# A change to a kernel

A Trainium2 kernel in Tile for eight cores. Each change is traced through the code before it is run; then its result is given, and at the end why.

## The inputs

From the reference program:

~~~python
kernel_name = 'mk_decoder_postln_d1_seqx_r8_18f8ac'
~~~

The reference program's inputs, by name, type and shape, before any split over the cores:

~~~text
x: bfloat16 [4, 256, 256]
ctx_1024: bfloat16 [4, 256, 128]
L0_attn_wq: bfloat16 [256, 256]
L0_attn_wk: bfloat16 [256, 256]
L0_attn_wv: bfloat16 [256, 256]
L0_attn_wo: bfloat16 [256, 256]
L0_attn_rel_pos: bfloat16 [127, 8]
L0_xattn_in_proj_w: bfloat16 [256, 128]
L0_xattn_conv_w: bfloat16 [256, 1, 4]
L0_xattn_conv_b: bfloat16 [256]
L0_xattn_x_proj_w: bfloat16 [40, 256]
L0_xattn_dt_proj_w: bfloat16 [256, 8]
L0_xattn_dt_proj_b: bfloat16 [256]
L0_xattn_A_log: bfloat16 [256, 16]
L0_xattn_D: bfloat16 [256]
L0_ffn_Wr: bfloat16 [256, 4]
L0_ffn_br: bfloat16 [4]
L0_ffn_Wg: bfloat16 [4, 256, 1024]
L0_ffn_Wu: bfloat16 [4, 256, 1024]
L0_ffn_Wd: bfloat16 [4, 1024, 256]
~~~

## The kernel

This version passes the check below.

~~~python
from contextlib import ExitStack
import concourse.bass as bass
import concourse.tile as tile
from concourse import mybir
from concourse.libnrt import get_dma_mask_from_physical
from concourse.replica_groups import get_cc_xor_peer_info
from concourse.libnrt import PhysicalAddress, logical_to_physical_core_id
F32 = mybir.dt.float32
BF = mybir.dt.bfloat16
F16 = mybir.dt.float16
U32 = mybir.dt.uint32
ACT = mybir.ActivationFunctionType
OP = mybir.AluOpType
AX = mybir.AxisListType
GROUP = [list(range(8))]
BATCH = ("core_a", "core_b")
RT8 = 8.0 ** 0.5
def input_shard_spec():
    return {
        "x": (BATCH, None, None),
        "ctx_1024": (BATCH, None, None),
        "L0_xattn_dt_proj_w": ("hbm", None),
        "L0_xattn_dt_proj_b": ("hbm",),
        "L0_xattn_A_log": ("hbm", None),
        "L0_xattn_D": ("hbm",),
    }
def bcast(ap, dim, n):
    a = [list(p) for p in ap.ap]
    a.insert(dim, [0, n])
    return bass.AP(ap.tensor, ap.offset, a)
def peer_of(arm):
    info = get_cc_xor_peer_info(arm.logical, 1, node_id_4=arm.node_id_4)
    return info.peer_pid, info.peer_routing_id, info.peer_dma_mask
def rank0_of(arm):
    src = logical_to_physical_core_id(arm.logical, arm.node_id_4)
    dst = logical_to_physical_core_id(arm.logical - arm.logical % 8, arm.node_id_4)
    pa = PhysicalAddress.from_phys(dst, node_id=arm.node_id_4)
    return pa.pnc, pa.rid, get_dma_mask_from_physical(src, dst)
def kernel(tc: tile.TileContext, ins: dict, outs: list) -> None:
    nc = tc.nc
    v, s, g, pe, sy = nc.vector, nc.scalar, nc.gpsimd, nc.tensor, nc.sync
    out = outs[0]
    I = {k.replace("L0_", ""): a for k, a in ins.items()}
    with (
        tc.tile_pool(name="cst", bufs=1) as P,
        tc.tile_pool(name="psS", bufs=4, space=bass.MemoryType.PSUM) as PS,
        tc.tile_pool(name="psM", bufs=3, space=bass.MemoryType.PSUM) as PM,
        tc.tile_pool(name="psY", bufs=1, space=bass.MemoryType.PSUM) as PY,
        tc.tile_pool(name="dr", bufs=1, space=bass.MemoryType.DRAM) as DR,
        ExitStack() as es,
    ):
        with tc.manual_schedule():
            ctxn = P.tile([128, 2, 128], BF, name="ctxn")
            ipn = P.tile([128, 2, 128], BF, name="ipn")
            xn = P.tile([128, 2, 256], BF, name="xn")
            cw = P.tile([128, 2, 4], BF, name="cw")
            cb = P.tile([128, 2, 1], BF, name="cb")
            xpn = P.tile([40, 2, 128], BF, name="xpn")
            relr = P.tile([127, 8], BF, name="relr")
            wn = {w: P.tile([128, 2, 256], BF, name="n" + w) for w in ("wq", "wk", "wv", "wo")}
            def load_w(eng, w):
                eng.dma_start(wn[w][:], I["attn_" + w][:, :].rearrange("(c p) i -> p c i", p=128))
            sy.dma_start(ctxn[:], I["ctx_1024"][0].rearrange("(c p) d -> p c d", p=128))
            s.dma_start(ipn[:], I["xattn_in_proj_w"][:, :].rearrange("(c p) d -> p c d", p=128))
            sy.dma_start(xn[:], I["x"][0].rearrange("(c p) d -> p c d", p=128))
            s.dma_start(cw[:], I["xattn_conv_w"][:, 0, :].rearrange("(c p) j -> p c j", p=128))
            load_w(sy, "wk")
            s.dma_start(cb[:], I["xattn_conv_b"][:].rearrange("(c p) -> p c", p=128).unsqueeze(2))
            load_w(sy, "wq")
            sy.dma_start(relr[:], I["attn_rel_pos"][:, :])
            sy.dma_start(xpn[:], I["xattn_x_proj_w"][:, :].rearrange("r (c p) -> r c p", p=128))
            load_w(sy, "wo")
            pid = sy.partition_id()
            own = sy.snap((pid % 2) * 128, min_val=0, max_val=128)
            oth = sy.snap(128 - own, min_val=0, max_val=128)
            wg = P.tile([128, 4, 2, 1024], BF, name="wg")
            wu = P.tile([128, 4, 2, 1024], BF, name="wu")
            wd = P.tile([128, 4, 8, 256], BF, name="wd")
            def load_e(e, which):
                if "g" in which:
                    sy.dma_start(wg[:, e], I["ffn_Wg"][e].rearrange("(c p) f -> p c f", p=128))
                if "u" in which:
                    sy.dma_start(wu[:, e], I["ffn_Wu"][e].rearrange("(c p) f -> p c f", p=128))
                if "d" in which:
                    sy.dma_start(wd[:, e], I["ffn_Wd"][e].rearrange("(c p) d -> p c d", p=128))
            ident = P.tile([128, 128], BF, name="ident")
            anti = P.tile([128, 128], BF, name="anti")
            clip = P.tile([128, 512], BF, name="clip")
            identf = P.tile([128, 128], F32, name="identf")
            warm = P.tile([128, 512], BF, name="warm")
            v.memset(ident[:], 0.0)
            v.memset(warm[:], 0.0)
            v.memset(anti[:], 0.0)
            v.memset(clip[:], 0.0)
            g.affine_select(out=ident[:], in_=ident[:], compare_op=OP.not_equal, fill=1.0, base=0,
                            pattern=[[-1, 128]], channel_multiplier=1)
            dtn = P.tile([128, 8], BF, name="dtn")
            g.dma_start(dtn[:], I["xattn_dt_proj_w"][:, :])
            par = P.tile([128, 2], BF, name="par")
            g.dma_start(par[:, 0:1], I["xattn_dt_proj_b"][:].unsqueeze(1))
            alog = P.tile([128, 16], BF, name="alog")
            g.dma_start(alog[:], I["xattn_A_log"][:, :])
            g.dma_start(par[:, 1:2], I["xattn_D"][:].unsqueeze(1))
            load_w(g, "wv")
            g.affine_select(out=clip[:], in_=clip[:], compare_op=OP.not_equal, fill=1.0, base=-192,
                            pattern=[[1, 512]], channel_multiplier=-1)
            g.affine_select(out=clip[:, 0:256], in_=clip[:, 0:256], compare_op=OP.is_gt, fill=1.0, base=-192,
                            pattern=[[1, 256]], channel_multiplier=1000)
            g.affine_select(out=clip[:, 256:512], in_=clip[:, 256:512], compare_op=OP.is_gt, fill=1.0, base=126062,
                            pattern=[[-1, 256]], channel_multiplier=-1000)
            g.affine_select(out=anti[:], in_=anti[:], compare_op=OP.not_equal, fill=1.0, base=-127,
                            pattern=[[1, 128]], channel_multiplier=1)
            wr = P.tile([128, 2, 4], BF, name="wr")
            brr = P.tile([1, 4], BF, name="brr")
            gp = g.partition_id()
            gh = g.snap(gp % 2, min_val=0, max_val=1)
            gown = g.snap(gh * 128, min_val=0, max_val=128)
            goth = g.snap(128 - gown, min_val=0, max_val=128)
            gr0 = g.snap(gh * 384, min_val=0, max_val=384)
            gr1 = g.snap(gh * 128 + 128, min_val=0, max_val=256)
            qsgn = P.tile([128, 1], F32, name="qsgn")
            ksgn = P.tile([128, 1], F32, name="ksgn")
            kone = P.tile([128, 1], F32, name="kone")
            ones = P.tile([1, 256], BF, name="ones")
            mhalf = P.tile([128, 1], F32, name="mhalf")
            iota4 = P.tile([128, 4], F32, name="iota4")
            Tq = P.tile([128, 2, 32, 4, 8], BF, name="Tq")
            Tk = P.tile([128, 2, 32, 4, 8], BF, name="Tk")
            VA = P.tile([128, 2, 32, 17], BF, name="VA")
            Mp = P.tile([128, 8, 4, 32], BF, name="Mp")
            lg = P.tile([128, 8], F32, name="lg")
            rx = P.tile([128, 128], F32, name="rx")
            every = P.tile([128, 8, 256], BF, name="every")
            v.memset(ones[:], 1.0)
            v.memset(mhalf[:], -0.5)
            for e in range(4):
                v.memset(iota4[:, e:e + 1], float(e))
            v.memset(lg[:], -3.0e38)
            v.memset(Tk[:, :, :, 3, :], 0.0)
            v.memset(Tq[:, :, :, 3, :], 0.0)
            v.memset(VA[:, :, :, 16:17], 1.0)
            v.memset(Mp[:], 0.0)
            vp = v.partition_id()
            vh = v.snap(vp % 2, min_val=0, max_val=1)
            vo = v.snap(1 - vh, min_val=0, max_val=1)
            def heat(n):
                pw_ = PM.tile([128, 512], F32, name="pheat", tag="m")
                for _ in range(n):
                    pe.matmul(pw_[:], lhsT=warm[:, 0:128], rhs=warm[:], start=True, stop=True)
            heat(5)
            v.tensor_copy(identf[:], ident[:])
            i4 = identf[:].rearrange("p (a r d) -> p a r d", a=4, r=4)
            v.tensor_reduce(out=qsgn[:], in_=i4[:, :, 1, :], axis=AX.XY, op=OP.add, negate=True)
            v.tensor_reduce(out=ksgn[:], in_=i4[:, :, 2, :], axis=AX.XY, op=OP.add, negate=True)
            v.tensor_reduce(out=kone[:], in_=i4[:, :, 3, 0:1], axis=AX.XY, op=OP.add)
            v.tensor_tensor(out=ksgn[:], in0=ksgn[:], in1=kone[:], op=OP.add)
            one1 = P.tile([1, 2], F32, name="one1")
            s.activation(one1[:, 0:1], mhalf[0:1], ACT.Tanh)
            pt = PM.tile([128, 4, 128], BF, name="pt", tag="m")
            for c in range(2):
                pe.transpose(pt[:, c], ctxn[:, c], ident[:])
            for c in range(2):
                pe.transpose(pt[:, 2 + c], ipn[:, c], ident[:])
            ctxT = P.tile([128, 4, 128], BF, name="ctxT")
            v.tensor_copy(ctxT[:], pt[:])
            xps = PM.tile([128, 2, 256], F32, name="xps", tag="m")
            for c in range(2):
                pe.matmul(xps[:, c], lhsT=ctxT[:, 2 + c], rhs=ctxT[:, 0:2].rearrange("p c l -> p (c l)"), start=True, stop=True)
            cwf = P.tile([128, 2, 5], F32, name="cwf")
            v.tensor_copy(cwf[:, :, 0:4], cw[:])
            v.tensor_copy(cwf[:, :, 4:5], cb[:])
            parf = P.tile([128, 2], F32, name="parf")
            g.tensor_scalar(out=parf[:, 0:1], in0=par[:, 0:1], scalar1=1.0, scalar2=1.0, op0=OP.mult, op1=OP.mult)
            g.tensor_scalar(out=parf[:, 1:2], in0=par[:, 1:2], scalar1=0.5, scalar2=1.0, op0=OP.mult, op1=OP.mult)
            px = PM.tile([128, 2, 2, 128], BF, name="px", tag="m")
            for c in range(2):
                for o in range(2):
                    pe.transpose(px[:, c, o], xn[:, o, c * 128:(c + 1) * 128], ident[:])
            xT = P.tile([128, 2, 2, 128], BF, name="xT")
            s.activation(xT[:], px[:], ACT.Copy)
            xTo = P.tile([128, 2, 128], BF, name="xTo")
            g.tensor_copy(xTo[:], xT[:, :, bass.ds(gh, 1), :].rearrange("p c a t -> p c (a t)"))
            xres = P.tile([128, 2, 128], BF, name="xres")
            xnf = xn[:].rearrange("p o d -> p (o d)")
            g.tensor_copy(xres[:, 0], xnf[:, bass.ds(gr0, 128)])
            g.tensor_copy(xres[:, 1], xnf[:, bass.ds(gr1, 128)])
            wT = {}
            def wtrans(w, eng):
                pw = PM.tile([128, 2, 256], BF, name="pw", tag="m")
                for c in range(2):
                    for o in range(2):
                        pe.transpose(pw[:, c, o * 128:(o + 1) * 128], wn[w][:, o, c * 128:(c + 1) * 128], ident[:])
                if w in ("wq", "wk"):
                    t = Tq if w == "wq" else Tk
                    for c in range(2):
                        s.activation(t[:, c, :, 0:3, :], bcast(pw[:, c].rearrange("p (h d) -> p h d", d=8), 2, 3), ACT.Copy)
                    wT[w] = t[:].rearrange("p c h r d -> p c (h r d)")
                else:
                    t = P.tile([128, 2, 256], BF, name="T" + w)
                    if eng is s:
                        s.activation(t[:], pw[:], ACT.Copy)
                    else:
                        eng.tensor_copy(t[:], pw[:])
                    wT[w] = t[:]
            QT = P.tile([128, 8, 128], BF, name="QT")
            KT = P.tile([128, 8, 256], BF, name="KT")
            QTn = P.tile([128, 8, 128], BF, name="QTn")
            hold = {}
            def qproj(half):
                pq = PM.tile([128, 4, 128], F32, name="pq", tag="m")
                for i in range(4):
                    t = half * 4 + i
                    for c in range(2):
                        pe.matmul(pq[:, i], lhsT=wT["wq"][:, c, t * 128:(t + 1) * 128], rhs=xTo[:, c], start=c == 0, stop=c == 1)
                qh = P.tile([128, 4, 128], BF, name="qh", tag="qh", bufs=2)
                s.activation(qh[:], pq[:], ACT.Copy)
                hold["q", half] = (qh, pq)
            def qlow(half):
                qh, pq = hold["q", half]
                sl = slice(half * 4, half * 4 + 4)
                v.scalar_tensor_tensor(out=QT[:, sl], in0=qh[:], scalar=qsgn[:], in1=pq[:], op0=OP.mult, op1=OP.add)
                g.tensor_scalar(out=QTn[:, sl], in0=QT[:, sl], scalar1=-1.0, scalar2=1.0, op0=OP.mult, op1=OP.mult)
            def kproj(i2):
                pk = PS.tile([128, 2, 256], F32, name="pk", tag="s")
                for i in range(2):
                    t = i2 * 2 + i
                    for c in range(2):
                        pe.matmul(pk[:, i], lhsT=wT["wk"][:, c, t * 128:(t + 1) * 128], rhs=xT[:, c].rearrange("p o t -> p (o t)"), start=c == 0, stop=c == 1)
                kh = P.tile([128, 2, 256], BF, name="kh", tag="kh", bufs=4)
                s.activation(kh[:], pk[:], ACT.Identity, bias=kone[:])
                hold["k", i2] = (kh, pk)
            def klow(i2):
                kh, pk = hold["k", i2]
                v.scalar_tensor_tensor(out=KT[:, i2 * 2:i2 * 2 + 2], in0=kh[:], scalar=ksgn[:], in1=pk[:], op0=OP.mult, op1=OP.add)
            xc = P.tile([128, 2, 256], F32, name="xc")
            th = P.tile([128, 2, 256], F32, name="th")
            u = P.tile([128, 2, 256], F32, name="u")
            def conv(c):
                v.tensor_scalar(out=xc[:, c], in0=xps[:, c], scalar1=cwf[:, c, 3:4], scalar2=cwf[:, c, 4:5], op0=OP.mult, op1=OP.add)
                for j in range(1, 4):
                    v.scalar_tensor_tensor(out=xc[:, c, j:], in0=xps[:, c, :256 - j], scalar=cwf[:, c, 3 - j:4 - j],
                                           in1=xc[:, c, j:], op0=OP.mult, op1=OP.add)
                s.activation(th[:, c], xc[:, c], ACT.Tanh, scale=0.5)
            def silu2(c):
                v.scalar_tensor_tensor(out=u[:, c], in0=th[:, c], scalar=1.0, in1=xc[:, c], op0=OP.add, op1=OP.mult)
            wtrans("wk", s)
            wtrans("wq", s)
            pxp = PM.tile([128, 2, 40], BF, name="pxp", tag="m")
            for c in range(2):
                pe.transpose(pxp[:, c], xpn[:, c], ident[0:40, 0:40])
            xpT = P.tile([128, 2, 40], F32, name="xpT")
            s.activation(xpT[:], pxp[:], ACT.Copy, scale=0.5)
            pdt = PM.tile([8, 128], BF, name="pdt", tag="m")
            pe.transpose(pdt[:], dtn[:], ident[:])
            dtT = P.tile([8, 128], F32, name="dtT")
            s.activation(dtT[:], pdt[:], ACT.Copy)
            conv(0)
            A = P.tile([128, 16], F32, name="A")
            s.activation(A[:], alog[:], ACT.Exp)
            An = P.tile([128, 16], F32, name="An")
            g.tensor_scalar(out=An[:], in0=A[:], scalar1=-1.0, scalar2=1.0, op0=OP.mult, op1=OP.mult)
            rsum = P.tile([127, 1], F32, name="rsum")
            v.tensor_reduce(out=rsum[:], in_=relr[:], axis=AX.X, op=OP.add)
            rsc = P.tile([127, 1], F32, name="rsc")
            v.tensor_scalar(out=rsc[:], in0=rsum[:], scalar1=RT8 / 8.0, scalar2=None, op0=OP.mult)
            rhl = P.tile([127, 2], BF, name="rhl")
            v.tensor_copy(rhl[:, 0:1], rsc[:])
            v.tensor_tensor(out=rhl[:, 1:2], in0=rsc[:], in1=rhl[:, 0:1], op=OP.subtract)
            kproj(0)
            pe_ = PM.tile([2, 512], F32, name="pe_", tag="m")
            pe.matmul(pe_[:], lhsT=rhl[:], rhs=clip[0:127, :], start=True, stop=True)
            ehl = P.tile([2, 512], BF, name="ehl")
            s.activation(ehl[:], pe_[:], ACT.Copy)
            kproj(1)
            conv(1)
            silu2(0)
            silu2(1)
            kproj(2)
            s.activation(one1[:, 1:2], mhalf[0:1], ACT.Softplus)
            klow(0)
            klow(1)
            pxd = PM.tile([40, 256], F32, name="pxd", tag="m")
            for c in range(2):
                pe.matmul(pxd[:], lhsT=xpT[:, c], rhs=u[:, c], start=c == 0, stop=c == 1)
            xds = P.tile([40, 256], F32, name="xds")
            v.tensor_copy(xds[:], pxd[:])
            kproj(3)
            pdl = PM.tile([128, 256], F32, name="pdl", tag="m")
            pe.matmul(pdl[:], lhsT=dtT[:], rhs=xds[0:8, :], start=True, stop=True)
            klow(2)
            qproj(0)
            dt = P.tile([128, 256], F32, name="dt")
            s.activation(dt[:], pdl[:], ACT.Softplus, bias=parf[:, 0:1])
            uo = P.tile([128, 256], F32, name="uo")
            g.tensor_copy(uo[:], u[:, bass.ds(gh, 1), :].rearrange("p a l -> p (a l)"))
            klow(3)
            qproj(1)
            qlow(0)
            dtu = P.tile([128, 256], F32, name="dtu")
            v.scalar_tensor_tensor(out=dtu[:], in0=dt[:], scalar=0.5, in1=uo[:], op0=OP.mult, op1=OP.mult)
            qlow(1)
            g.dma_start(wr[:], I["ffn_Wr"][:, :].rearrange("(c p) e -> p c e", p=128))
            g.dma_start(brr[:], I["ffn_br"][:].unsqueeze(0))
            wrf = P.tile([128, 2, 4], F32, name="wrf")
            g.memset(every[:], 0.0)
            cc = es.enter_context(tc.collective(replica_groups=GROUP, shared_outs=[rx[:], every[:]], sems=2))
            load_e(0, "g")
            load_e(0, "u")
            ebuf = DR.tile([2, 512], BF, name="ebuf")
            sy.dma_start(ebuf[:, :], ehl[:])
            bias = P.tile([128, 2, 256], BF, name="bias")
            eb = ebuf[:, :]
            sy.dma_start(bias[:], bass.AP(eb.tensor, eb.offset + oth, [[1, 128], [512, 2], [1, 256]]))
            bcd = DR.tile([32, 256], F32, name="bcd")
            sy.dma_start(bcd[:, :], xds[8:40, :])
            BC = []
            bd = bcd[:, :]
            def load_bc(n2):
                t = P.tile([128, 2, 2, 256], F32, name="BC", tag="BC", bufs=5)
                for x_ in range(2):
                    sy.dma_start(t[:, x_], bass.AP(bd.tensor, bd.offset + (x_ * 16 + n2 * 2) * 256, [[0, 128], [256, 2], [1, 256]]))
                BC.append(t)
            for n2 in range(8):
                load_bc(n2)
            load_e(0, "d")
            for e in range(1, 4):
                load_e(e, "gud")
            py = PY.tile([128, 256], F32, name="py", tag="y")
            mb = {}
            def m_dA(n2):
                dA = P.tile([128, 2, 256], F32, name="dA", tag="dA", bufs=3)
                g.memset(dA[:, :, 0:1], 0.0)
                for i in range(2):
                    n = n2 * 2 + i
                    s.activation(dA[:, i, 1:256], dt[:, 1:256], ACT.Exp, scale=An[:, n:n + 1])
                mb["dA", n2] = dA
            def m_dBu(n2):
                dBu = P.tile([128, 2, 256], F32, name="dBu", tag="dBu", bufs=3)
                g.tensor_tensor(out=dBu[:], in0=bcast(dtu[:], 1, 2), in1=BC[n2][:, 0], op=OP.mult)
                mb["dBu", n2] = dBu
            def m_scan(n2):
                H = P.tile([128, 2, 256], F32, name="H", tag="H", bufs=2)
                v.tensor_tensor_scan(out=H[:].rearrange("p n l -> p (n l)"), data0=mb["dA", n2][:].rearrange("p n l -> p (n l)"),
                                     data1=mb["dBu", n2][:].rearrange("p n l -> p (n l)"), initial=0.0, op0=OP.mult, op1=OP.add)
                mb["H", n2] = H
            def m_C(n2, eng):
                HC = P.tile([128, 2, 256], F32, name="HC", tag="HC", bufs=4)
                eng.tensor_tensor(out=HC[:], in0=mb["H", n2][:], in1=BC[n2][:, 1], op=OP.mult)
                mb["HC", n2] = HC
            def m_y(n2):
                for i in range(2):
                    n = n2 * 2 + i
                    pe.matmul(py[:], lhsT=identf[:], rhs=mb["HC", n2][:, i], start=n == 0, stop=n == 15)
            S1 = P.tile([128, 6, 4, 256], BF, name="S1")
            banks1 = []
            def pass1(t2):
                for j in range(4):
                    if t2 == 0:
                        ps = PS.tile([128, 2, 256], F32, name="ps", tag="s")
                        banks1.append(ps)
                        for hl in range(2):
                            pe.matmul(ps[:], lhsT=anti[:], rhs=bcast(bias[:, hl], 1, 2), start=hl == 0, stop=hl == 1)
                for i in range(2):
                    t = t2 * 2 + i
                    if t2:
                        for j in range(4):
                            pe.matmul(banks1[j][:, i], lhsT=QTn[32 * j:32 * j + 32, t - 2], rhs=KT[32 * j:32 * j + 32, t - 2], start=False, stop=True, skip_group_check=True)
                    for j in range(4):
                        pe.matmul(banks1[j][:, i], lhsT=QT[32 * j:32 * j + 32, t], rhs=KT[32 * j:32 * j + 32, t], start=False, stop=True, skip_group_check=True)
                for j in range(4):
                    if t2 < 3:
                        s.activation(S1[:, t2 * 2:t2 * 2 + 2, j], banks1[j][:], ACT.Copy)
            def maxdirect(t2):
                for j in range(4):
                    v.tensor_reduce(out=Mp[:, t2 * 2:t2 * 2 + 2, j, 24], in_=banks1[j][:], axis=AX.X, op=OP.max, negate=True)
            def maxtree(t0, t1):
                sl = slice(t0, t1)
                for w in (128, 64, 32, 16):
                    v.tensor_tensor(out=S1[:, sl, :, 0:w], in0=S1[:, sl, :, 0:w], in1=S1[:, sl, :, w:2 * w], op=OP.max)
                v.tensor_reduce(out=Mp[:, sl, :, 24], in_=S1[:, sl, :, 0:16], axis=AX.X, op=OP.max, negate=True)
            QM = P.tile([128, 8, 128], BF, name="QM")
            QMn = P.tile([128, 4, 128], BF, name="QMn")
            def addmax(half):
                pm = PM.tile([128, 4, 128], F32, name="pm", tag="m")
                for i in range(4):
                    t = half * 4 + i
                    pe.matmul(pm[:, i], lhsT=Mp[:, t].rearrange("p a b -> p (a b)"), rhs=ident[:], start=True, stop=True)
                sl = slice(half * 4, half * 4 + 4)
                v.tensor_tensor(out=QM[:, sl], in0=QT[:, sl], in1=pm[:], op=OP.add)
                if half == 0:
                    v.tensor_scalar(out=QMn[:], in0=QM[:, sl], scalar1=-1.0, scalar2=None, op0=OP.mult)
            PT = P.tile([128, 2, 2, 4, 4, 128], F16, name="PT")
            banks2 = {}
            def pass2(kc, th2):
                for j in range(4):
                    if th2 == 0:
                        ps = PS.tile([128, 4, 128], F32, name="ps2", tag="s")
                        banks2[j] = ps
                        for hl in range(2):
                            pe.matmul(ps[:], lhsT=bias[:, hl, kc * 128:(kc + 1) * 128], rhs=bcast(anti[:], 1, 4), start=hl == 0, stop=hl == 1)
                for i in range(4):
                    t = th2 * 4 + i
                    if th2:
                        for j in range(4):
                            pe.matmul(banks2[j][:, i], lhsT=KT[32 * j:32 * j + 32, t - 4, kc * 128:(kc + 1) * 128], rhs=QMn[32 * j:32 * j + 32, i],
                                      start=False, stop=True, skip_group_check=True)
                    for j in range(4):
                        pe.matmul(banks2[j][:, i], lhsT=KT[32 * j:32 * j + 32, t, kc * 128:(kc + 1) * 128], rhs=QM[32 * j:32 * j + 32, t],
                                  start=False, stop=True, skip_group_check=True)
                for j in range(4):
                    s.activation(PT[:, th2, kc, j], banks2[j][:], ACT.Exp, scale=1.0 / RT8)
            ctxs = P.tile([128, 2, 2, 16, 8], F32, name="ctxs")
            rec = P.tile([128, 32], F32, name="rec")
            cT = P.tile([128, 2, 2, 128], BF, name="cT")
            def pv_(th2):
                pctx = PM.tile([128, 16, 17], F32, name="pctx", tag="m")
                for i in range(4):
                    for j in range(4):
                        h = i * 4 + j
                        for kc in range(2):
                            pe.matmul(pctx[:, h], lhsT=PT[:, th2, kc, j, i], rhs=VA[:, kc, th2 * 16 + h], start=kc == 0, stop=kc == 1)
                hs = slice(th2 * 16, th2 * 16 + 16)
                v.reciprocal(rec[:, hs], pctx[:, :, 16])
                v.tensor_tensor(out=ctxs[:, th2].rearrange("p l h d -> p h l d"), in0=pctx[:, :, 0:16].rearrange("p h (l d) -> p h l d", d=8),
                                in1=bcast(bcast(rec[:, hs], 2, 2), 3, 8), op=OP.mult)
                pct = PM.tile([128, 128], F32, name="pct", tag="m")
                for hl in range(2):
                    pe.matmul(pct[:], lhsT=ctxs[:, th2, hl].rearrange("p h d -> p (h d)"), rhs=identf[:], start=hl == 0, stop=hl == 1)
                s.activation(cT[:, 0, th2], pct[:], ACT.Copy)
                v.tensor_tensor(out=cT[:, 1, th2], in0=pct[:], in1=cT[:, 0, th2], op=OP.subtract)
            def vproj():
                wtrans("wv", v)
                for o in range(2):
                    pv = PM.tile([128, 256], F32, name="pv", tag="m")
                    for c in range(2):
                        pe.matmul(pv[:], lhsT=xT[:, c, o], rhs=wT["wv"][:, c], start=c == 0, stop=c == 1)
                    pvh = pv[:].rearrange("p (h d) -> p h d", d=8)
                    v.tensor_copy(VA[:, o, :, 0:8], pvh)
                    v.tensor_tensor(out=VA[:, o, :, 8:16], in0=pvh, in1=VA[:, o, :, 0:8], op=OP.subtract)
            pass1(0)
            m_dBu(0)
            m_dBu(1)
            m_dA(0)
            m_dA(1)
            pass1(1)
            m_scan(0)
            m_C(0, g)
            m_scan(1)
            m_C(1, v)
            m_dBu(2)
            m_dA(2)
            pass1(2)
            maxtree(0, 4)
            m_y(0)
            m_scan(2)
            m_dBu(3)
            m_dA(3)
            addmax(0)
            pass1(3)
            m_y(1)
            m_scan(3)
            m_C(2, g)
            m_dA(4)
            maxdirect(3)
            pass2(0, 0)
            m_C(3, v)
            m_dBu(4)
            maxtree(4, 6)
            addmax(1)
            m_y(2)
            m_dBu(5)
            m_dA(5)
            m_scan(4)
            m_C(4, g)
            pass2(0, 1)
            m_y(3)
            m_dBu(6)
            m_dA(6)
            m_scan(5)
            m_C(5, v)
            vproj()
            m_y(4)
            pass2(1, 0)
            m_dBu(7)
            m_dA(7)
            m_scan(6)
            m_C(6, v)
            m_y(5)
            wtrans("wo", v)
            woT = P.tile([128, 2, 256], BF, name="woT")
            pass2(1, 1)
            g.tensor_copy(woT[:, :, 0:128], wT["wo"][:, :, bass.ds(gown, 128)])
            g.tensor_copy(woT[:, :, 128:256], wT["wo"][:, :, bass.ds(goth, 128)])
            m_scan(7)
            m_C(7, v)
            pv_(0)
            m_y(6)
            pv_(1)
            m_y(7)
            pz = PM.tile([128, 256], F32, name="pz", tag="m")
            pe.matmul(pz[:], lhsT=ident[:], rhs=xres[:].rearrange("p a b -> p (a b)"), start=True, stop=False)
            for c in range(2):
                for hl in range(2):
                    pe.matmul(pz[:], lhsT=cT[:, hl, c], rhs=woT[:, c], start=False, stop=c == 1 and hl == 1)
            yDn = P.tile([128, 256], F32, name="yDn")
            v.scalar_tensor_tensor(out=yDn[:], in0=uo[:], scalar=parf[:, 1:2], in1=py[:], op0=OP.mult, op1=OP.add)
            yD = P.tile([128, 2, 128], F32, name="yD")
            g.tensor_copy(yD[:, 0], yDn[:, bass.ds(gown, 128)])
            g.tensor_copy(yD[:, 1], yDn[:, bass.ds(goth, 128)])
            def layernorm(src, dst, nm):
                st = P.tile([128, 6], F32, name="st" + nm)
                v.bn_stats(st[:], src)
                mv = P.tile([128, 2], F32, name="mv" + nm)
                v.bn_aggr(mv[:], st[:])
                rs = P.tile([128, 1], F32, name="rs" + nm)
                ve = P.tile([128, 1], F32, name="ve" + nm)
                v.tensor_scalar(out=ve[:], in0=mv[:, 1:2], scalar1=1e-5, scalar2=None, op0=OP.add)
                g.tensor_tensor(out=rs[:], in0=ve[:], in1=mhalf[:], op=OP.pow)
                v.tensor_scalar(out=dst, in0=src, scalar1=mv[:, 0:1], scalar2=rs[:], op0=OP.subtract, op1=OP.mult)
            x1 = P.tile([128, 256], F32, name="x1")
            layernorm(pz[:], x1[:], "1")
            tg = P.tile([128, 256], F32, name="tg")
            s.activation(tg[:], x1[:], ACT.Tanh, scale=0.5)
            gx = P.tile([128, 256], F32, name="gx")
            v.scalar_tensor_tensor(out=gx[:], in0=yD[:].rearrange("p a b -> p (a b)"), scalar=0.5, in1=x1[:], op0=OP.mult, op1=OP.mult)
            r = P.tile([128, 256], F32, name="r")
            v.scalar_tensor_tensor(out=r[:], in0=tg[:], scalar=1.0, in1=gx[:], op0=OP.add, op1=OP.mult)
        for arm in tc.SwitchCoreId([mybir.EngineType.Pool], n=128):
            p_, rid, mask = peer_of(arm)
            cc.remote_dma(rx[:], r[:, 128:256], remote_sem=cc.sems[0], pid=p_, routing_id=rid, dma_engine_mask=mask)
            cc.wait_inc(cc.sems[0], bin(mask).count("1"), acquire=[rx[:]])
        heat(14)
        pr = PM.tile([128, 2, 128], F32, name="pr", tag="m")
        pe.matmul(pr[:, 0], lhsT=r[:, 0:128], rhs=identf[:], start=True, stop=True)
        pe.matmul(pr[:, 1], lhsT=rx[:], rhs=identf[:], start=True, stop=True)
        z2 = P.tile([128, 256], F32, name="z2")
        v.tensor_tensor(out=z2[:], in0=x1[:], in1=pr[:].rearrange("p a b -> p (a b)"), op=OP.add)
        heat(7)
        x2 = P.tile([128, 256], F32, name="x2")
        layernorm(z2[:], x2[:], "2")
        px2 = PM.tile([128, 2, 128], F32, name="px2", tag="m")
        for c in range(2):
            pe.matmul(px2[:, c], lhsT=x2[:, c * 128:(c + 1) * 128], rhs=identf[:], start=True, stop=True)
        x2T = P.tile([128, 2, 128], BF, name="x2T")
        x2f = P.tile([128, 2, 128], F32, name="x2f")
        v.tensor_copy(x2T[:, bass.ds(vh, 1), :], px2[:, 0:1])
        v.tensor_copy(x2T[:, bass.ds(vo, 1), :], px2[:, 1:2])
        v.tensor_copy(x2f[:, bass.ds(vh, 1), :], px2[:, 0:1])
        v.tensor_copy(x2f[:, bass.ds(vo, 1), :], px2[:, 1:2])
        x2n = P.tile([128, 256], F32, name="x2n")
        g.tensor_copy(x2n[:, bass.ds(gown, 128)], x2[:, 0:128])
        g.tensor_copy(x2n[:, bass.ds(goth, 128)], x2[:, 128:256])
        g.tensor_copy(wrf[:], wr[:])
        pl = PM.tile([128, 4], F32, name="pl", tag="m")
        for c in range(2):
            pe.matmul(pl[:], lhsT=x2f[:, c], rhs=wrf[:, c], start=c == 0, stop=False)
        pe.matmul(pl[:], lhsT=ones[:, 0:128], rhs=brr[:], start=False, stop=True)
        acc = P.tile([128, 256], F32, name="acc")
        oneh = P.tile([128, 4], F32, name="oneh")
        for e in range(4):
            py2 = PM.tile([128, 256], F32, name="py2", tag="m")
            hT = P.tile([128, 8, 128], BF, name="hT", tag="hT", bufs=2)
            for f2 in range(2):
                pg = PS.tile([128, 4, 128], F32, name="pg", tag="s")
                pu = PS.tile([128, 4, 128], F32, name="pu", tag="s")
                for w_, p_ in ((wg, pg), (wu, pu)):
                    for i in range(4):
                        f = f2 * 4 + i
                        for c in range(2):
                            pe.matmul(p_[:, i], lhsT=w_[:, e, c, f * 128:(f + 1) * 128], rhs=x2T[:, c], start=c == 0, stop=c == 1)
                sg = P.tile([128, 4, 128], BF, name="sg", tag="sg", bufs=2)
                s.activation(sg[:], pg[:], ACT.Silu)
                v.tensor_tensor(out=hT[:, f2 * 4:f2 * 4 + 4], in0=sg[:], in1=pu[:], op=OP.mult)
            if e == 0:
                v.tensor_copy(lg[:, 0:4], pl[:])
                mx = P.tile([128, 8], F32, name="mx")
                v.max(mx[:], lg[:])
                ix = P.tile([128, 8], U32, name="ix")
                v.max_index(ix[:], mx[:], lg[:])
                ixf = P.tile([128, 1], F32, name="ixf")
                v.tensor_copy(ixf[:], ix[:, 0:1])
                v.tensor_scalar(out=oneh[:], in0=iota4[:], scalar1=ixf[:], scalar2=None, op0=OP.is_equal)
            for f in range(8):
                pe.matmul(py2[:], lhsT=hT[:, f], rhs=wd[:, e, f], start=f == 0, stop=f == 7)
            if e == 3:
                nmx = P.tile([128, 1], F32, name="nmx")
                v.tensor_scalar(out=nmx[:], in0=mx[:, 0:1], scalar1=-1.0, scalar2=sg[:, 0, 0:1], op0=OP.mult, op1=OP.bypass)
                el = P.tile([128, 4], F32, name="el")
                den = P.tile([128, 1], F32, name="den")
                s.activation(el[:], lg[:, 0:4], ACT.Exp, bias=nmx[:], accum_out=den[:])
                topw = P.tile([128, 1], F32, name="topw")
                v.reciprocal(topw[:], den[:])
                ot3 = P.tile([128, 1], F32, name="ot3")
                v.tensor_tensor(out=ot3[:], in0=oneh[:, 3:4], in1=topw[:], op=OP.mult)
                zp = P.tile([128, 256], F32, name="zp")
                v.scalar_tensor_tensor(out=zp[:], in0=acc[:], scalar=topw[:], in1=x2n[:], op0=OP.mult, op1=OP.add)
                z3 = P.tile([128, 256], F32, name="z3")
                v.scalar_tensor_tensor(out=z3[:], in0=py2[:], scalar=ot3[:], in1=zp[:], op0=OP.mult, op1=OP.add)
            elif e == 0:
                v.tensor_scalar(out=acc[:], in0=py2[:], scalar1=oneh[:, 0:1], scalar2=None, op0=OP.mult)
            else:
                v.scalar_tensor_tensor(out=acc[:], in0=py2[:], scalar=oneh[:, e:e + 1], in1=acc[:], op0=OP.mult, op1=OP.add)
        x3 = P.tile([128, 256], BF, name="x3")
        layernorm(z3[:], x3[:], "3")
        for arm in tc.SwitchCoreId([mybir.EngineType.Pool], n=128):
            p_, rid, mask = rank0_of(arm)
            me = arm.logical % 8
            cc.remote_dma(every[:, me], x3[:], remote_sem=cc.sems[1], pid=p_, routing_id=rid, dma_engine_mask=mask)
            if me == 0:
                tot = 0
                for r_ in range(8):
                    src = logical_to_physical_core_id(arm.logical + r_, arm.node_id_4)
                    tot += bin(get_dma_mask_from_physical(src, int(arm.pa.phys))).count("1")
                cc.wait_inc(cc.sems[1], tot, acquire=[every[:]])
        sy.dma_start(out=out[:, :, :].rearrange("b (h p) d -> p (b h) d", p=128), in_=every[:])
~~~

## The check

Each version is built for the chip and then run in the instruction-level simulator with its race detector on. The run must end, and the outputs must be finite and agree with the reference within bounds. A version can fail by a data race, a semaphore race, a deadlock, NaN or inf, wrong values, a read of memory that it has not written, or a refusal by the build. The simulator fills memory that was never written with NaN and refuses most reads of bytes that still belong to an earlier tile. Tile gives a tile its slot at its first write; tiles of one tag take their slots in the order in which the code first writes them, while other ready work may be reordered; a deadlock over slots is found when the kernel is built.

## Change 1, to the kernel above

~~~diff
--- before.py
+++ after.py
@@ -102,6 +102,10 @@
             g.dma_start(alog[:], I["xattn_A_log"][:, :])
             g.dma_start(par[:, 1:2], I["xattn_D"][:].unsqueeze(1))
             load_w(g, "wv")
+            wr = P.tile([128, 2, 4], BF, name="wr")
+            brr = P.tile([1, 4], BF, name="brr")
+            g.dma_start(wr[:], I["ffn_Wr"][:, :].rearrange("(c p) e -> p c e", p=128))
+            g.dma_start(brr[:], I["ffn_br"][:].unsqueeze(0))
             g.affine_select(out=clip[:], in_=clip[:], compare_op=OP.not_equal, fill=1.0, base=-192,
                             pattern=[[1, 512]], channel_multiplier=-1)
             g.affine_select(out=clip[:, 0:256], in_=clip[:, 0:256], compare_op=OP.is_gt, fill=1.0, base=-192,
@@ -110,8 +114,6 @@
                             pattern=[[-1, 256]], channel_multiplier=-1000)
             g.affine_select(out=anti[:], in_=anti[:], compare_op=OP.not_equal, fill=1.0, base=-127,
                             pattern=[[1, 128]], channel_multiplier=1)
-            wr = P.tile([128, 2, 4], BF, name="wr")
-            brr = P.tile([1, 4], BF, name="brr")
             gp = g.partition_id()
             gh = g.snap(gp % 2, min_val=0, max_val=1)
             gown = g.snap(gh * 128, min_val=0, max_val=128)
@@ -184,6 +186,10 @@
             xnf = xn[:].rearrange("p o d -> p (o d)")
             g.tensor_copy(xres[:, 0], xnf[:, bass.ds(gr0, 128)])
             g.tensor_copy(xres[:, 1], xnf[:, bass.ds(gr1, 128)])
+            wrf = P.tile([128, 2, 4], F32, name="wrf")
+            g.tensor_copy(wrf[:], wr[:])
+            g.memset(every[:], 0.0)
+            cc = es.enter_context(tc.collective(replica_groups=GROUP, shared_outs=[rx[:], every[:]], sems=2))
             wT = {}
             def wtrans(w, eng):
                 pw = PM.tile([128, 2, 256], BF, name="pw", tag="m")
@@ -254,11 +260,11 @@
             pe.transpose(pdt[:], dtn[:], ident[:])
             dtT = P.tile([8, 128], F32, name="dtT")
             s.activation(dtT[:], pdt[:], ACT.Copy)
-            conv(0)
             A = P.tile([128, 16], F32, name="A")
             s.activation(A[:], alog[:], ACT.Exp)
             An = P.tile([128, 16], F32, name="An")
             g.tensor_scalar(out=An[:], in0=A[:], scalar1=-1.0, scalar2=1.0, op0=OP.mult, op1=OP.mult)
+            conv(0)
             rsum = P.tile([127, 1], F32, name="rsum")
             v.tensor_reduce(out=rsum[:], in_=relr[:], axis=AX.X, op=OP.add)
             rsc = P.tile([127, 1], F32, name="rsc")
@@ -266,15 +272,15 @@
             rhl = P.tile([127, 2], BF, name="rhl")
             v.tensor_copy(rhl[:, 0:1], rsc[:])
             v.tensor_tensor(out=rhl[:, 1:2], in0=rsc[:], in1=rhl[:, 0:1], op=OP.subtract)
-            kproj(0)
+            conv(1)
             pe_ = PM.tile([2, 512], F32, name="pe_", tag="m")
             pe.matmul(pe_[:], lhsT=rhl[:], rhs=clip[0:127, :], start=True, stop=True)
             ehl = P.tile([2, 512], BF, name="ehl")
             s.activation(ehl[:], pe_[:], ACT.Copy)
-            kproj(1)
-            conv(1)
+            kproj(0)
             silu2(0)
             silu2(1)
+            kproj(1)
             kproj(2)
             s.activation(one1[:, 1:2], mhalf[0:1], ACT.Softplus)
             klow(0)
@@ -299,11 +305,6 @@
             dtu = P.tile([128, 256], F32, name="dtu")
             v.scalar_tensor_tensor(out=dtu[:], in0=dt[:], scalar=0.5, in1=uo[:], op0=OP.mult, op1=OP.mult)
             qlow(1)
-            g.dma_start(wr[:], I["ffn_Wr"][:, :].rearrange("(c p) e -> p c e", p=128))
-            g.dma_start(brr[:], I["ffn_br"][:].unsqueeze(0))
-            wrf = P.tile([128, 2, 4], F32, name="wrf")
-            g.memset(every[:], 0.0)
-            cc = es.enter_context(tc.collective(replica_groups=GROUP, shared_outs=[rx[:], every[:]], sems=2))
             load_e(0, "g")
             load_e(0, "u")
             ebuf = DR.tile([2, 512], BF, name="ebuf")
@@ -351,7 +352,7 @@
                 for i in range(2):
                     n = n2 * 2 + i
                     pe.matmul(py[:], lhsT=identf[:], rhs=mb["HC", n2][:, i], start=n == 0, stop=n == 15)
-            S1 = P.tile([128, 6, 4, 256], BF, name="S1")
+            S1 = P.tile([128, 8, 4, 256], BF, name="S1")
             banks1 = []
             def pass1(t2):
                 for j in range(4):
@@ -368,16 +369,16 @@
                     for j in range(4):
                         pe.matmul(banks1[j][:, i], lhsT=QT[32 * j:32 * j + 32, t], rhs=KT[32 * j:32 * j + 32, t], start=False, stop=True, skip_group_check=True)
                 for j in range(4):
-                    if t2 < 3:
+                    if t2 < 3 or j < 2:
                         s.activation(S1[:, t2 * 2:t2 * 2 + 2, j], banks1[j][:], ACT.Copy)
             def maxdirect(t2):
-                for j in range(4):
+                for j in range(2, 4):
                     v.tensor_reduce(out=Mp[:, t2 * 2:t2 * 2 + 2, j, 24], in_=banks1[j][:], axis=AX.X, op=OP.max, negate=True)
-            def maxtree(t0, t1):
+            def maxtree(t0, t1, js=4):
                 sl = slice(t0, t1)
                 for w in (128, 64, 32, 16):
-                    v.tensor_tensor(out=S1[:, sl, :, 0:w], in0=S1[:, sl, :, 0:w], in1=S1[:, sl, :, w:2 * w], op=OP.max)
-                v.tensor_reduce(out=Mp[:, sl, :, 24], in_=S1[:, sl, :, 0:16], axis=AX.X, op=OP.max, negate=True)
+                    v.tensor_tensor(out=S1[:, sl, 0:js, 0:w], in0=S1[:, sl, 0:js, 0:w], in1=S1[:, sl, 0:js, w:2 * w], op=OP.max)
+                v.tensor_reduce(out=Mp[:, sl, 0:js, 24], in_=S1[:, sl, 0:js, 0:16], axis=AX.X, op=OP.max, negate=True)
             QM = P.tile([128, 8, 128], BF, name="QM")
             QMn = P.tile([128, 4, 128], BF, name="QMn")
             def addmax(half):
@@ -437,35 +438,36 @@
                     pvh = pv[:].rearrange("p (h d) -> p h d", d=8)
                     v.tensor_copy(VA[:, o, :, 0:8], pvh)
                     v.tensor_tensor(out=VA[:, o, :, 8:16], in0=pvh, in1=VA[:, o, :, 0:8], op=OP.subtract)
-            pass1(0)
             m_dBu(0)
             m_dBu(1)
             m_dA(0)
             m_dA(1)
-            pass1(1)
+            pass1(0)
             m_scan(0)
             m_C(0, g)
+            m_dA(2)
+            pass1(1)
             m_scan(1)
             m_C(1, v)
             m_dBu(2)
-            m_dA(2)
+            m_dA(3)
             pass1(2)
+            m_scan(2)
+            m_y(0)
+            m_dBu(3)
             maxtree(0, 4)
-            m_y(0)
-            m_scan(2)
-            m_dBu(3)
-            m_dA(3)
-            addmax(0)
-            pass1(3)
-            m_y(1)
-            m_scan(3)
             m_C(2, g)
             m_dA(4)
+            pass1(3)
+            addmax(0)
+            m_y(1)
             maxdirect(3)
+            m_scan(3)
+            m_dBu(4)
             pass2(0, 0)
+            maxtree(4, 6)
+            maxtree(6, 8, 2)
             m_C(3, v)
-            m_dBu(4)
-            maxtree(4, 6)
             addmax(1)
             m_y(2)
             m_dBu(5)
@@ -479,8 +481,8 @@
             m_scan(5)
             m_C(5, v)
             vproj()
+            pass2(1, 0)
             m_y(4)
-            pass2(1, 0)
             m_dBu(7)
             m_dA(7)
             m_scan(6)
@@ -493,10 +495,10 @@
             g.tensor_copy(woT[:, :, 128:256], wT["wo"][:, :, bass.ds(goth, 128)])
             m_scan(7)
             m_C(7, v)
+            m_y(6)
             pv_(0)
-            m_y(6)
+            m_y(7)
             pv_(1)
-            m_y(7)
             pz = PM.tile([128, 256], F32, name="pz", tag="m")
             pe.matmul(pz[:], lhsT=ident[:], rhs=xres[:].rearrange("p a b -> p (a b)"), start=True, stop=False)
             for c in range(2):
@@ -550,7 +552,6 @@
         x2n = P.tile([128, 256], F32, name="x2n")
         g.tensor_copy(x2n[:, bass.ds(gown, 128)], x2[:, 0:128])
         g.tensor_copy(x2n[:, bass.ds(goth, 128)], x2[:, 128:256])
-        g.tensor_copy(wrf[:], wr[:])
         pl = PM.tile([128, 4], F32, name="pl", tag="m")
         for c in range(2):
             pe.matmul(pl[:], lhsT=x2f[:, c], rhs=wrf[:, c], start=c == 0, stop=False)
~~~

### Trace

1. The diff, hunk by hunk.
- `wr` and `brr` (tiles and their two Pool DMAs) move up to just after `load_w(g, "wv")`. Their old declarations and old DMAs are removed.
- `wrf`, its copy from `wr`, `g.memset(every[:], 0.0)` and `cc = es.enter_context(tc.collective(...))` move up to after the `xres` copies. The late `wrf` copy is removed.
- `conv(0)` moves below `An`; `conv(1)` moves ahead of `pe_`; `kproj(0)` and `kproj(1)` move later. Tags touched: "m" (`xps`, `pe_`), "s" (`pk`), `kh`.
- `S1` grows from `[128, 6, 4, 256]` to `[128, 8, 4, 256]` BF.
- `pass1(3)` copies banks j = 0, 1 into `S1[:, 6:8]`; `maxdirect` keeps j = 2, 3; `maxtree` gains `js`.
- Main sequence: `m_dBu`, `m_dA`, `m_scan`, `m_y`, `pass1`, `addmax` and `maxtree` are reordered. Tags: dA 3, dBu 3, H 2, HC 4, BC 5, "s" 4, "m" 3.

2. Are the moved router tiles written before they are read? `g.dma_start(wr[:], ...)` precedes `g.tensor_copy(wrf[:], wr[:])`, and Tile generates the wait. `wrf` is next read by the `pl` matmul, and `brr` is read there too. The names are unchanged and each tile is declared once.

3. Does the earlier collective expose `rx` or `every` to a local access after peers may write? `every` and `rx` are declared before `v.memset(ones[:], 1.0)`, so the names exist at the new place. The only local write of `every` is the memset, directly ahead of `tc.collective`. `rx` has no local write at all. The reads come after `cc.wait_inc(cc.sems[0], ..., acquire=[rx[:]])` and the `sems[1]` wait. A peer arriving sooner meets a zeroed `every` and an untouched `rx`. What `tc.collective` emits is not printed; every core executes it at the same place, so no core skips it. No increment or wait count changes.

4. Can the conv and kproj reordering close a cycle over "m"? `xps` holds a slot until the last vector read in `conv(1)`. Vector order is `conv(0)`, rsum, rsc, rhl, `conv(1)`. These need `xps`, `cwf` and `relr`, nothing from ScalarE. No vector step before `conv(1)` waits on `pw` for wq or `pxp`. `pe_` needs `rhl` and `clip`, both issued earlier. `silu2` needs `th`; the two Tanh activations are queued on ScalarE ahead of `ehl`, and depend only on `xc`. `kproj(0..3)` take the four "s" slots, and `klow(0)` still follows `kproj(2)`. There is no cycle.

5. Do the split maxima cover every entry of `Mp[:, t, j, 24]`? For t = 0..3, `maxtree(0, 4)` covers j = 0..3 after `pass1(0)` and `pass1(1)`. For t = 4, 5, `maxtree(4, 6)` comes after `pass1(2)`. For t = 6, 7, `maxtree(6, 8, 2)` covers j = 0, 1 and `maxdirect(3)` covers j = 2, 3. The copies `if t2 < 3 or j < 2` write exactly `S1[:, 6:8, 0:2]`, all that the js = 2 tree reads. `addmax(0)` follows the first tree, and `addmax(1)` follows the other three steps. `QMn` is written by `addmax(0)` before `pass2(0, 1)` reads it. The values are the same maxima.

6. Can `pass2(0, 0)` get its "s" slots? Banks j = 0, 1 end with ScalarE copies in `pass1(3)`, and j = 2, 3 end with `maxdirect(3)`. That reduce follows the `addmax(0)` add on VectorE, whose `pm` matmul precedes `pass2(0, 0)` on TensorE. Nothing needed comes later in a queue.

7. Rings in the scan part. First trips: `m_dA(3)` reuses dA(0), freed by `m_scan(0)`; `m_dBu(3)` likewise. `m_scan(2)` reuses H(0), freed by `m_C(0, g)`. Middle: `m_dA(4)` needs `m_scan(1)`, `m_dBu(4)` needs `m_scan(1)`, `m_scan(3)` needs `m_C(1, v)`, `m_scan(4)` needs `m_C(2, g)`, and `m_C(4, g)` needs `m_y(0)`. Last: `m_scan(7)` needs `m_C(5, v)` and `m_C(7, v)` needs `m_y(3)`. All of these stand earlier in code. `m_y` still runs 0 to 7, so `start=n == 0` comes first and `stop=n == 15` last.

8. Does `S1` still fit? It grows from 6·4·256·2 = 12288 to 16384 bytes per partition. Every tile of P has its own name with bufs=1, or a tag with given bufs, so the total can be formed, with 32-byte padding.
- Front loads ctxn to wn: 512+512+1024+32+32+512+32+4096 = 6752.
- wg, wu, wd: 3·16384 = 49152; sum 55904.
- ident, anti, clip, identf, warm: 3072; sum 58976.
- dtn, par, alog, wr, brr: 160; signs, ones, mhalf, iota4: 672; sum 59808.
- Tq, Tk, VA, Mp, lg, rx, every: 17056; sum 76864.
- one1, ctxT, cwf, parf, xT, xTo, xres, Twv, Two: 5248; sum 82112.
- QT, KT, QTn, qh×2, kh×4: 14336; xc, th, u: 6144; sum 102592.
- xpT, dtT, A, An, rsum, rsc, rhl: 1056; sum 103648.
- ehl, xds, dt, uo, dtu, wrf, bias: 6176; sum 109824.
- BC×5: 20480; dA×3, dBu×3, H×2, HC×4: 24576; sum 154880.
- S1 16384, QM 2048, QMn 1024, PT 16384: sum 190720.
- ctxs, rec, cT: 3200; woT, yDn, yD: 3072; three layernorm sets: 384; sum 197376.
- x1, tg, gx, r, z2, x2, x2T, x2f, x2n, acc, oneh: 9760; sum 207136.
- hT×2, sg×2: 6144; small router tiles: 256; zp, z3, x3: 2560; sum 216096.

9. Against what limit? The Trainium skill's SBUF page gives 224 KiB active less 16 KiB of DMA descriptor scratch, about 208 KiB, or 212992 bytes. The old total is 216096 − 4096 = 212000, which fits with 992 bytes spare. The new total is over by 3104 bytes. Does another hunk give space back? `wr`, `brr` and `wrf` only move, and no `bufs` shrinks. Different tags do not share slots, and P stays open to the end, so the excess remains.

10. Weighing. Ordering, coverage, rings and the collective all trace clean. The one fault is space: pool P asks for 216096 bytes against 212992, and allocation would fail at build on every schedule, before anything runs. The remaining doubt is whether the builder's exact limit is the stated one; the old total landing just below it supports that figure. The forecast is a refusal by the build for lack of SBUF.

Verdict before the run: the build refuses it (chance of passing: 27 in 100).

### Result

The version was refused by the build.

~~~text
ValueError: Not enough space for pool "cst" with 211.03125 kb per partition, max_allocated=0 in MemoryType.SB. There was 207.8740234375 kb per partition left
Pool allocated at kernel.py:59
~~~

## Trying a fix

Steps 8 and 9 found it: 216096 bytes are the message's 211.03125 kb for pool "cst". The builder's limit is 207.8740234375 kb, 212863 bytes, so the excess is 3233. Growing `S1` added 4096; `S1[:, 0:2]`, dead after `maxtree(0, 4)`, can hold `pass1(3)`'s copies.

~~~diff
--- before.py
+++ after.py
@@ -353,5 +353,5 @@
                     n = n2 * 2 + i
                     pe.matmul(py[:], lhsT=identf[:], rhs=mb["HC", n2][:, i], start=n == 0, stop=n == 15)
-            S1 = P.tile([128, 8, 4, 256], BF, name="S1")
+            S1 = P.tile([128, 6, 4, 256], BF, name="S1")
             banks1 = []
             def pass1(t2):
@@ -371,5 +371,6 @@
                 for j in range(4):
                     if t2 < 3 or j < 2:
-                        s.activation(S1[:, t2 * 2:t2 * 2 + 2, j], banks1[j][:], ACT.Copy)
+                        r0 = t2 * 2 % 6
+                        s.activation(S1[:, r0:r0 + 2, j], banks1[j][:], ACT.Copy)
             def maxdirect(t2):
                 for j in range(2, 4):
@@ -377,7 +378,8 @@
             def maxtree(t0, t1, js=4):
                 sl = slice(t0, t1)
+                sr = slice(t0 % 6, t0 % 6 + t1 - t0)
                 for w in (128, 64, 32, 16):
-                    v.tensor_tensor(out=S1[:, sl, 0:js, 0:w], in0=S1[:, sl, 0:js, 0:w], in1=S1[:, sl, 0:js, w:2 * w], op=OP.max)
-                v.tensor_reduce(out=Mp[:, sl, 0:js, 24], in_=S1[:, sl, 0:js, 0:16], axis=AX.X, op=OP.max, negate=True)
+                    v.tensor_tensor(out=S1[:, sr, 0:js, 0:w], in0=S1[:, sr, 0:js, 0:w], in1=S1[:, sr, 0:js, w:2 * w], op=OP.max)
+                v.tensor_reduce(out=Mp[:, sl, 0:js, 24], in_=S1[:, sr, 0:js, 0:16], axis=AX.X, op=OP.max, negate=True)
             QM = P.tile([128, 8, 128], BF, name="QM")
             QMn = P.tile([128, 4, 128], BF, name="QMn")
~~~

The pool returns to 212000 bytes, 863 under the builder's limit. The new risk is reuse: the copies of `pass1(3)` must wait for `maxtree(0, 4)`, which precedes them in code and needs only `pass1(0)`, `pass1(1)` and earlier VectorE work, so no cycle arises. `maxtree(6, 8, 2)` reads rows 0:2 but writes `Mp[:, 6:8]`. What remains is a fault in the reordering or the earlier collective that the refusal hid; none shows in the trace. Chance of passing: 88 in 100.

The patched version passed the check.

The pass confirms that reusing `S1[:, 0:2]` cures the fault, though the patched version was not run on a chip. It gives up an overlap: copies in `pass1(3)` now wait for `maxtree(0, 4)`. The earlier VectorE work ahead of that tree includes `m_scan(2)`, which waits for `dA` from ScalarE and `dBu` from Pool, both issued earlier. Cutting `BC` to `bufs=4` would return 4096 bytes, untested.

## Why change 1 failed

A pool must fit in the space that the build leaves per partition. Each separately named tile of `cst` with `bufs=1` keeps its own slot until the pool closes, and a tag keeps `bufs` slots, so moving a tile frees nothing. What protected these lines before was the six-row `S1`, which left the pool less than one kilobyte under that limit.

On a chip. The build refuses this version, so no program exists and nothing reaches a chip.

The trace in hindsight. The forecast was right, and by the real cause. Step 8 decided it: its total is the message's to the byte.

Step 9's limit is false: "212992 bytes" is the Trainium skill's approximate 208 KiB taken as exact, while the message leaves 212863. Hence "992 bytes spare" should be 863, and "over by 3104 bytes" should be 3233. Step 10 repeats "216096 bytes against 212992". The verdict does not change.

The result settles step 10's doubt about the exact limit, which lies 129 bytes below the assumed one. The pass of the patched version bears out that no second fault stood behind the refusal: the reordering and the earlier collective, whose emitted code step 3 left open, are in it and pass the check.

To carry over. When a change enlarges or adds a tile, or raises a `bufs`, in a nearly full pool, add up the whole pool in bytes with padding, and check whether any other hunk gives space back; moved tiles do not. Treat the 208 KiB figure as approximate, since here the builder offered 129 bytes less.
